# A change to a kernel

A Trainium2 kernel in raw Bass. Each change is traced through the code before it is run; then its result is given, and at the end why.

## The inputs

From the reference program:

~~~python
kernel_name = 'mk_gnn_preln_d4_gnn_r8_c9e156'
~~~

The reference program's inputs, by name, type and shape:

~~~text
x: float32 [6250, 64]
src: int32 [206250]
dst: int32 [206250]
edge_attr_8: float32 [206250, 8]
edge_type_16: int32 [206250]
edge_weight: float32 [206250]
L0_gnn_basis_msg_wt: float32 [64, 64, 16]
L0_gnn_basis_msg_bias: float32 [64, 16]
L0_gnn_basis_self_wt: float32 [64, 64, 16]
L0_gnn_basis_self_bias: float32 [64, 16]
L0_gnn_lin_comb: float32 [1, 16]
L1_gnn_weight: float32 [16, 64, 64]
L3_gnn_W_src: float32 [64, 64]
L3_gnn_b_src: float32 [64]
L3_gnn_W_tgt: float32 [64, 64]
L3_gnn_b_tgt: float32 [64]
L3_gnn_W_edge: float32 [64, 8]
L3_gnn_b_edge: float32 [64]
L3_gnn_W1: float32 [64, 192]
L3_gnn_b1: float32 [64]
L3_gnn_W2: float32 [32, 64]
L3_gnn_b2: float32 [32]
L3_gnn_W3: float32 [1, 32]
L3_gnn_b3: float32 [1]
~~~

## The kernel

This version passes the check below. Parts that the changes do not touch are left out, as marked.

~~~python
from contextlib import ExitStack
import concourse.bass as bass
from concourse import mybir
F32 = mybir.dt.float32
I32 = mybir.dt.int32
I16 = mybir.dt.int16
ALU = mybir.AluOpType
ACT = mybir.ActivationFunctionType
AX = mybir.AxisListType
P = 128
LN_EPS = 1e-5
L2_EPS = 1e-12
NEG_SLOPE = 0.01
G = 8
R = 4
def gnn_kernel(nc, x, src, dst, edge_attr, etype, eweight, msg_wt, msg_b, self_wt, self_b, lin, rel_w,
               W_src, b_src, W_tgt, b_tgt, W_edge, b_edge, W1, b1, W2, b2, W3, b3, out):
    N, D = x.shape
    E = src.shape[0]
    EA = edge_attr.shape[1]
    NREL = rel_w.shape[0]
    NBASE = msg_wt.shape[2]
    H2 = W2.shape[0]
    NODE_BLOCKS = -(-N // P)
    BG = 4
    NJ = -(-NODE_BLOCKS // BG)
    NB = NJ * BG
    NP = NB * P
    TILES = -(-E // P)
    assert NJ % 2 == 1 and NJ >= 5
    NC = -(-(TILES + NODE_BLOCKS - 1) // P)
    STEPS = NC * P
    assert STEPS % (G * R) == 0 and D == 64 and G * EA == 64 and H2 == 32
    NG = STEPS // G
    PAD_DST = NODE_BLOCKS * P - 1
    assert PAD_DST >= N
    DA = D + 1
    NH = 3
    assert NC % 2 == 1 and NC >= 5
    assert NB * P + P < 2 ** 15
    LN_SPLIT = 2 * BG
    RW = (4 + EA) * P + 1
    NT = G
    ACC_ROWS = NP + P
    EDGE = 2
    with ExitStack() as ctx:
        def sb(name, shape, dt=F32):
            return ctx.enter_context(nc.sbuf_tensor(name, shape, dt))
        def sem(name):
            return ctx.enter_context(nc.semaphore(name))
        def dram(name, shape, dt=F32):
            return nc.dram_tensor(name, shape, dt).ap()
        rec_d = dram("rec_d", (STEPS, RW), I32)
        start_d = dram("start_d", (STEPS,))
        blk_d = dram("blk_d", (STEPS,), I32)
        rel_d = dram("rel_d", (STEPS, P), I16)
        attr_s = dram("attr_s", (NG, P, G * EA))
        tab0 = dram("tab0", (NP, D))
        tab1 = dram("tab1", (NP, NREL * D))
        acc_d = [[dram(f"acc_d{m}_{t}", (ACC_ROWS, D)) for t in range(NT)] for m in range(NH)]
        src_d = dram("src_d", (STEPS, P), I16)
        tab3 = dram("tab3", (NP, 2 * D))
        X = sb("X", [P, NB * D])
        H = sb("H", [P, NB * DA])
        TMP = sb("TMP", [P, NB * D])
        AG = sb("AG", [P, NB * D])
        Xv = X[:].rearrange("p (b f) -> p b f", f=D)
        Hv = H[:].rearrange("p (b f) -> p b f", f=DA)[:, :, 0:D]
        Hone = H[:].rearrange("p (b f) -> p b f", f=DA)[:, :, D:DA]
        TMPv = TMP[:].rearrange("p (b f) -> p b f", f=D)
        AGv = AG[:].rearrange("p (b f) -> p b f", f=D)
        s1 = sb("s1", [P, NB])
        s2 = sb("s2", [P, NB])
        s3 = sb("s3", [P, NB])
        srcT = sb("srcT", [P, STEPS], I32)
        rowT = sb("rowT", [P, STEPS], I32)
        relT = sb("relT", [P, STEPS])
        wT = sb("wT", [P, STEPS])
        blkR = sb("blkR", [1, STEPS], I32)
        idx = sb("idx", [P, R, G], I32)
        gat = sb("gat", [P, R, G * 2 * D])
        S = sb("S", [P, 2, G, P])
        ST = sb("ST", [P, 2, G, P])
        attrG = sb("attrG", [P, R, G * EA])
# ... lines 85 to 94 left out
        TO = sb("TO", [P, BG * NREL * D])
        HS = sb("HS", [P, 2, BG * DA])
        HT = sb("HT", [DA, 2, BG * P])
# ... lines 98 to 107 left out
        WR = sb("WR", [D, NREL * D])
# ... lines 109 to 140 left out
        blkf = sb("blkf", [P, 1])
        blki = sb("blki", [P, 1], I32)
        fld = gat[:, 2, 0:4 * P]
        fld16 = gat[:, 2, 4 * P:5 * P].bitcast(I16).rearrange("p (t e) -> p t e", t=2)
        eo = gat[:, 3, :]
        ps = [ctx.enter_context(nc.psum_tensor(f"ps{i}", [P, 512], F32)) for i in range(8)]
        SEMS = """src_rows gathers_begun turns_begun zero_ok pool_const const_ok edges_in lin_in w_in w0_ok rel_in mlp_in mlp_const mlp_T mlp_Tc
            mlp_mm mlp_c web_in rec_out attr_out start_out start_in base_mm tcol_ok stair_f
            stair_T stair_e stair_out tiles_ok blk_in stair_done dve stair_d x_in ln_var ln_std ln_ok hs_ok
            hT_ps ht_ok proj_ps proj_mv nrm_in nrm_out tabs_zero hop_go hop_ST hop_M msg_ps msg_ok sum_ps rows_ok dup_ok sum_mv idx_ok mm_ok S_ok acc_ok
            esc_ok ST_ok aT_ps aT_ok pre_ps pre_ok h1_ps h1_sb h1_ok h2_ps h2_sb h2_ok e_ps ge_ok pass_ok out_in
            """.split()
        sems = {n: sem(n) for n in SEMS}
        gather_ok = [sem(f"gather_ok{r}") for r in range(R)]
        scat_ok = [sem(f"scat_ok{h}") for h in range(2)]
        rows_in = [sem(f"rows_in{r}") for r in range(R)]
        attr_in = [sem(f"attr_in{r}") for r in range(R)]
        tab_out = [sem(f"tab_out{h}") for h in range(2)]
        stair_g = [sem(f"stair_g{h}") for h in range(2)]
        sum_in = [sem(f"sum_in{h}") for h in range(2)]
        block = ctx.enter_context(nc.Block())
        s_ = sems
        FULL = E // STEPS
        REST = E - FULL * STEPS
        NFULL = N // P
        PZ = next(u for u in range(1, 64) if ACC_ROWS % (P * u) == 0 and ACC_ROWS // (P * u) <= G)
        NREST = N - NFULL * P
        TF = E // P
        EREST = (E - TF * P) * EA
        assert 0 < EREST and STEPS - TF - 1 <= P and P * EA <= 2 * G * D
        def wait(eng, semaphore, value):
            if not isinstance(value, int) or value > 0:
                eng.wait_ge(semaphore, value)
        def turns(eng, n, body):
            body(0)
            with eng.Fori(1, n - 1) as i:
                body(i)
            body(n - 1)
        def column_turns(eng, body):
            body(0, 0)
            with eng.Fori(0, (NC - 3) // 2) as i:
                for h in range(2):
                    body(i * 2 + (h + 1), 1 - h)
            body(NC - 2, 1)
            body(NC - 1, 0)
        @block.sync
        def _(sp):
# ... lines 188 to 197 left out
            sp.dma_start(linB[:], lin.to_broadcast([DA, NBASE])).then_inc(s_["w_in"], 16)
            sp.dma_start(WR[:].rearrange("i (r o) -> i r o", r=NREL), rel_w.rearrange("r i o -> i r o")).then_inc(s_["rel_in"], 16)
            col = lambda a: a.rearrange("(p u) -> p u", u=1)
            sp.wait_ge(s_["zero_ok"], 2)
# ... lines 202 to 221 left out
            sp.dma_start(rec_d.rearrange("(p c) j -> p c j", c=NC)[:, :, RW - 1:RW], q[:].bitcast(I32).rearrange("p (c u) -> p c u", u=1),
                         allow_slow_non_contiguous=True).then_inc(s_["rec_out"], 16)
            sp.wait_ge(s_["start_out"], 16)
            sp.dma_start(startB, start_d.rearrange("(u s) -> u s", u=1).to_broadcast([P, STEPS])).then_inc(s_["start_in"], 16)
            def tables(n, tab, width):
                hb = BG // 2
                def group(j):
                    for h in range(2):
                        sp.wait_ge(s_["proj_mv"], (n * NJ + j) * BG + (h + 1) * hb)
                        if not isinstance(j, int):
                            sp.sem_inc(s_["turns_begun"], 1)
                        sp.dma_start(tab.rearrange("(p b) f -> p b f", p=P)[:, bass.ds(j * BG + h * hb, hb), :],
                                     TO[:, h * hb * width:(h + 1) * hb * width].rearrange("p (b f) -> p b f", f=width)).then_inc(tab_out[h], 16)
                turns(sp, NJ, group)
            tables(0, tab0, D)
            with sp.Fori(0, NC) as c:
                sp.wait_ge(s_["stair_f"], c + 1)
                sp.dma_start(rel_d[bass.ds(c * P, P), :], fld16[:, 1, :]).then_inc(s_["stair_out"], 16)
                sp.dma_start(src_d[bass.ds(c * P, P), :], fld16[:, 0, :]).then_inc(s_["stair_out"], 16)
                sp.dma_start(blk_d[bass.ds(c * P, P)].rearrange("(p u) -> p u", u=1), blki[:]).then_inc(s_["stair_out"], 16)
                sp.wait_ge(s_["stair_e"], c + 1)
                sp.dma_start(attr_s[bass.ds(c * (P // G), P // G), :, :].rearrange("g p m -> p g m"),
# ... lines 244 to 252 left out
            for m in range(NH):
                for t in range(NT):
                    sp.wait_ge(s_["mm_ok"], R + 1 + (m * NT + t) * ((NG - 2 * R) // (NH * NT)))
                    sp.dma_start(acc_d[m][t].rearrange("(p u b) f -> p u (b f)", p=P, u=PZ),
                                 pre[:, 0, 0:ACC_ROWS * D // (P * PZ)].rearrange("p (v w) -> p v w", v=1).to_broadcast([P, PZ, ACC_ROWS * D // (P * PZ)])).then_inc(s_["tabs_zero"], 16)
            tables(1, tab1, NREL * D)
            for m in range(NH):
                sp.wait_ge(s_["hop_go"], 2 * m + 1)
                def rows(i):
                    for r in range(R):
                        g = i * R + r
                        wait(sp, s_["hop_M"], m * NG + g - R + 1)
                        for t, tab in enumerate((rel_d, src_d)):
                            sp.dma_start(raw[:, r, t, :], tab[bass.ds(g * G, G), :].rearrange("(u k) e -> u (k e)", u=1)
                                         .to_broadcast([P, G * P])).then_inc(rows_in[r], 16)
                turns(sp, NG // R, rows)
                for h in range(2):
                    sp.wait_ge(scat_ok[h], (m + 1) * NG * 16 * (G // 2))
                sp.wait_ge(s_["hop_go"], 2 * m + 2)
                for t in range(NT):
                    if t >= 2:
                        sp.wait_ge(s_["sum_mv"], m * NT + t - 1)
                    sp.dma_start((TMPv, TO[:, 0:NB * D].rearrange("p (b f) -> p b f", f=D))[t % 2],
                                 acc_d[m][t][0:NP, :].rearrange("(p b) f -> p b f", p=P)).then_inc(sum_in[t % 2], 16)
            tables(2, tab3, 2 * D)
            sp.wait_ge(s_["proj_mv"], 3 * NJ * BG)
            def edge_rows(i):
                for r in range(R):
                    g = i * R + r
                    wait(sp, s_["ST_ok"], g - R + 1)
                    sp.dma_start(raw[:, r, 0, :], rel_d[bass.ds(g * G, G), :].rearrange("(u k) e -> u (k e)", u=1)
                                 .to_broadcast([P, G * P])).then_inc(rows_in[r], 16)
                    wait(sp, s_["aT_ps"], g - R + 1)
                    sp.dma_start(attrG[:, r, :], attr_s[bass.ds(g, 1), :, :].rearrange("g p m -> (g p) m")).then_inc(attr_in[r], 16)
            for h in range(2):
                sp.wait_ge(tab_out[h], 48 * NJ)
            turns(sp, NG // R, edge_rows)
            sp.wait_ge(s_["pass_ok"], 1)
            sp.dma_start(out[0:NFULL * P, :].rearrange("(b p) f -> p b f", p=P), Xv[:, 0:NFULL, :]).then_inc(s_["out_in"], 16)
            sp.dma_start(out[NFULL * P:N, :], Xv[0:NREST, NFULL, :]).then_inc(s_["out_in"], 16)
            sp.wait_ge(s_["out_in"], 32)
        @block.gpsimd
        def _(pool):
# ... lines 296 to 306 left out
            def records(c, h):
                pool.wait_ge(s_["tcol_ok"], c + 1)
                if not isinstance(c, int):
                    pool.sem_inc(s_["gathers_begun"], 1)
                pool.indirect_dma_start(rec_buf[h][:, 0:RW].bitcast(I32), None, rec_d,
                                        bass.IndirectOffsetOnAxis(ap=tcol[:, h:h + 1], axis=0)).then_inc(stair_g[h], 16)
            column_turns(pool, records)
            def gathers(n, table, width):
                with pool.Fori(0, NG // R) as i:
                    for r in range(R):
                        pool.wait_ge(s_["idx_ok"], i * R + n * NG + r + 1)
                        pool.sem_inc(s_["gathers_begun"], 1)
                        for k in range(G):
                            pool.indirect_dma_start(gat[:, r, k * width:(k + 1) * width], None, table,
                                                    bass.IndirectOffsetOnAxis(ap=idx[:, r, k:k + 1], axis=0)).then_inc(gather_ok[r], 16)
            for h in range(2):
                pool.wait_ge(tab_out[h], 16 * NJ)
            pool.wait_ge(s_["attr_out"], 16 * NC)
            gathers(0, tab0, D)
            for h in range(2):
                pool.wait_ge(tab_out[h], 32 * NJ)
            gathers(1, tab1.rearrange("n (r f) -> (n r) f", f=D), D)
            pool.wait_ge(s_["tabs_zero"], 16 * NH * NT)
            for m in range(NH):
                def scatters(i):
                    for r in range(R):
# ... lines 333 to 336 left out
                        for k in range(G):
                            if k % (G // 2) == 0:
                                h = k // (G // 2)
                                wait(pool, scat_ok[h], (m * NG + g) * 16 * (G // 2))
                                if not isinstance(g, int):
                                    pool.sem_inc(s_["gathers_begun"], 1)
                            pool.indirect_dma_start(acc_d[m][k], bass.IndirectOffsetOnAxis(ap=idx[:, r, k:k + 1], axis=0),
                                                    gat[:, r, k * D:(k + 1) * D], None, compute_op=ALU.add).then_inc(scat_ok[k // (G // 2)], 16)
                turns(pool, NG // R, scatters)
            for h in range(2):
                pool.wait_ge(tab_out[h], 48 * NJ)
            gathers(EDGE, tab3, 2 * D)
        @block.scalar
        def _(act):
            parts = [0]
            def std(b0, b1):
                parts[0] += 1
                act.wait_ge(s_["ln_var"], parts[0])
                act.activation(s3[:, b0:b1], s2[:, b0:b1], ACT.Sqrt).then_inc(s_["ln_std"], 1)
            std(0, LN_SPLIT)
            std(LN_SPLIT, NB)
            act.wait_ge(s_["mlp_T"], 1)
            act.copy(W1t[:], ps[0][0:D, 0:4 * D]).then_inc(s_["mlp_Tc"], 1)
            act.copy(W2t[:], ps[1][:, 0:2 * H2])
            act.copy(W3t[:], ps[1][0:2 * H2, P:P + 2]).then_inc(s_["mlp_Tc"], 2)
            act.wait_ge(s_["mlp_mm"], 1)
            act.wait_ge(s_["zero_ok"], 2)
            act.copy(W4[:], ps[2][0:DA, 0:4 * D]).then_inc(s_["mlp_c"], 1)
            act.activation(b1c[:], ps[3][:, 0:1], ACT.Identity, bias=b1s[:, 0:1]).then_inc(s_["mlp_c"], 1)
            act.copy(We[:], ps[3][0:EA, D:2 * D]).then_inc(s_["mlp_c"], 1)
            def turn(n, ln_parts):
                def stage(j, q):
                    wait(act, s_["hT_ps"], n * NJ + j - 1)
                    act.copy(HS[:, q, :], H[:, bass.ds(j * (BG * DA), BG * DA)]).then_inc(s_["hs_ok"], 1)
                    act.wait_ge(s_["hT_ps"], n * NJ + j + 1)
                    wait(act, s_["proj_ps"], (n * NJ + j - 1) * BG)
                    act.copy(HT[:, q, :], ps[q][0:DA, :]).then_inc(s_["ht_ok"], 1)
                def move(j):
                    for b in range(BG):
                        if b % 2 == 0:
                            wait(act, tab_out[b // 2], (n * NJ + j) * 16)
                        act.wait_ge(s_["proj_ps"], (n * NJ + j) * BG + b + 1)
                        bank = 2 + 2 * (b % 2)
                        block_cols = bass.ds(j * (BG * D) + b * D, D)
                        if n == 0:
                            act.copy(TO[:, b * D:(b + 1) * D], ps[bank][:, 0:D])
                            ins = act.copy(AG[:, block_cols], ps[bank][:, D:2 * D])
                        elif n == 1:
                            act.copy(TO[:, b * NREL * D:b * NREL * D + 512], ps[bank][:])
                            ins = act.copy(TO[:, b * NREL * D + 512:(b + 1) * NREL * D], ps[bank + 1][:])
                        else:
                            act.copy(TO[:, b * 2 * D:(b + 1) * 2 * D], ps[bank][:, 0:2 * D])
                            act.copy(TMP[:, block_cols], ps[bank][:, 2 * D:3 * D])
                            ins = act.copy(AG[:, block_cols], ps[bank][:, 3 * D:4 * D])
                        ins.then_inc(s_["proj_mv"], 1)
                act.wait_ge(s_["ln_ok"], ln_parts - 1)
                stage(0, 0)
                stage(1, 1)
                move(0)
                if n > 0:
                    std(LN_SPLIT, NB)
                act.wait_ge(s_["ln_ok"], ln_parts)
                stage(2, 0)
                move(1)
                with act.Fori(1, (NJ - 1) // 2) as i:
                    for h in range(2):
                        stage(i * 2 + (h + 1), 1 - h)
                        move(i * 2 + h)
                move(NJ - 1)
            turn(0, 2)
            def attributes(c):
                act.wait_ge(s_["stair_T"], c + 1)
                wait(act, s_["attr_out"], c * 16)
                for hb in range(2):
                    o = eo.rearrange("p (s a) -> p a s", a=EA)[:, 4 * hb:4 * hb + 4, :]
                    ins = act.copy(o, ps[5 + hb][:].rearrange("p (a s) -> p a s", a=4))
                ins.then_inc(s_["stair_e"], 1)
            turns(act, NC, attributes)
            def indices(n, table):
                with act.Fori(0, NG // R) as i:
                    for r in range(R):
                        act.wait_ge(s_["mm_ok"], i * R + n * NG + r + 1)
                        act.copy(idx[:, r, :], table[:, bass.ds(i * (R * G) + r * G, G)]).then_inc(s_["idx_ok"], 1)
            act.wait_ge(s_["stair_done"], 1)
            indices(0, srcT)
            act.wait_ge(s_["nrm_in"], 1)
            act.activation(s3[:], s2[:], ACT.Sqrt).then_inc(s_["nrm_out"], 1)
            std(0, LN_SPLIT)
            turn(1, 4)
            indices(1, rowT)
            std(0, NB)
            for m in range(NH):
                def out_rows(i):
                    for r in range(R):
                        g = i * R + r
                        act.wait_ge(s_["sum_ps"], m * NG + g + 1)
                        for h in range(2):
                            wait(act, scat_ok[h], (m * NG + g - R + 1) * 16 * (G // 2))
                        act.copy(idx[:, r, :], rowT[:, bass.ds(g * G, G)])
                        act.copy(gat[:, r, 0:G * D], ps[2 + r % 2][:]).then_inc(s_["rows_ok"], 1)
                turns(act, NG // R, out_rows)
            std(0, LN_SPLIT)
            turn(2, 7)
            for r in range(R):
                act.wait_ge(s_["mm_ok"], EDGE * NG + r + 1)
                act.copy(idx[:, r, :], srcT[:, r * G:(r + 1) * G]).then_inc(s_["idx_ok"], 1)
            def attr_turn(g, h):
                act.wait_ge(s_["aT_ps"], g + 1)
                act.copy(attrT[:, h, :], ps[5 * h][0:G * EA, 0:P]).then_inc(s_["aT_ok"], 1)
            def edges(i):
                for r in range(R):
# ... lines 448 to 457 left out
                    act.wait_ge(s_["mm_ok"], g + (EDGE * NG + R))
                    act.copy(idx[:, q, :], srcT[:, bass.ds((g + (R - 1)) * G, G)]).then_inc(s_["idx_ok"], 1)
            attr_turn(0, 0)
            attr_turn(1, 1)
            turns(act, NG // R, edges)
        @block.tensor
        def _(pe):
# ... lines 465 to 472 left out
            pe.transpose(ps[2][0:DA, 2 * D:3 * D], At[:], ident[0:D, 0:D]).then_inc(s_["mlp_T"], 1)
            pe.wait_ge(s_["mlp_Tc"], 3)
            pe.matmul(ps[2][0:DA, D:2 * D], As[:], W1t[:, 0:D], start=True, stop=True)
            pe.matmul(ps[2][0:DA, 3 * D:4 * D], At[:], W1t[:, D:2 * D], start=True, stop=True)
            pe.matmul(ps[3][:, 0:1], W1t[:, 2 * D:4 * D], be[:], start=True, stop=True)
            pe.matmul(ps[3][0:EA, D:2 * D], Ae[:], W1t[:, 2 * D:3 * D], start=True, stop=True).then_inc(s_["mlp_mm"], 1)
            pe.wait_ge(s_["base_mm"], 1)
            pe.matmul(ps[7][:, 0:1], lower[:], tot[:], start=True, stop=True).then_inc(s_["base_mm"], 1)
            def project(n, w, width, k):
                def turn(j, q):
                    pe.wait_ge(s_["hs_ok"], n * NJ + j + 1)
                    wait(pe, s_["ht_ok"], n * NJ + j - 1)
                    for b in range(BG):
                        ins = pe.transpose(ps[q][0:DA, b * P:(b + 1) * P], HS[:, q, b * DA:(b + 1) * DA], ident[:])
                    ins.then_inc(s_["hT_ps"], 1)
                def products(j, q):
                    pe.wait_ge(s_["ht_ok"], n * NJ + j + 1)
                    for b in range(BG):
                        bank = 2 + 2 * (b % 2)
                        wait(pe, s_["proj_mv"], (n * NJ + j) * BG + b - 1)
                        for w0 in range(0, width, 512):
                            c = min(512, width - w0)
                            ins = pe.matmul(ps[bank + w0 // 512][:, 0:c], HT[0:k, q, b * P:(b + 1) * P], w[0:k, w0:w0 + c],
                                            start=True, stop=True)
                        ins.then_inc(s_["proj_ps"], 1)
                turn(0, 0)
                for j in (0, 1):
                    turn(j + 1, 1 - j)
                    products(j, j)
                with pe.Fori(1, (NJ - 1) // 2) as i:
                    for h in range(2):
                        turn(i * 2 + (h + 1), 1 - h)
                        products(i * 2 + h, h)
                products(NJ - 1, 0)
            def segment(n):
                def groups(i):
                    for r in range(R):
                        pe.wait_ge(gather_ok[r], i * (16 * G) + (n * (NG // R) + 1) * 16 * G)
                        pe.wait_ge(s_["S_ok"], i * R + n * NG + r + 1)
                        wait(pe, s_["acc_ok"], (i * R + n * NG + r - 1) * G)
                        for k in range(G):
                            ins = pe.matmul(ps[6 + r % 2][:, k * D:(k + 1) * D], S[:, r % 2, k, :], gat[:, r, k * D:(k + 1) * D],
                                            start=True, stop=True)
                        ins.then_inc(s_["mm_ok"], 1)
                turns(pe, NG // R, groups)
            pe.wait_ge(s_["mlp_c"], 3)
            pe.wait_ge(s_["w0_ok"], 1)
            project(0, W0, 2 * D, DA)
            pe.wait_ge(s_["proj_mv"], NJ * BG)
            def columns(c, h):
                pe.wait_ge(s_["stair_f"], c + 1)
                for f in range(4):
                    src_ap = fld[:, f * P:(f + 1) * P] if f != 2 else rec_buf[h][:, 2 * P:3 * P]
                    pe.transpose(ps[4][:, f * P:(f + 1) * P], src_ap, ident[:])
                wait(pe, s_["stair_e"], c)
                for a in range(EA):
                    ins = pe.transpose(ps[5 + a // 4][:, (a % 4) * P:(a % 4 + 1) * P],
                                       rec_buf[h][:, 4 * P:(4 + EA) * P].rearrange("p (e a) -> p a e", a=EA)[:, a, :], ident[:])
                ins.then_inc(s_["stair_T"], 1)
            column_turns(pe, columns)
            pe.wait_ge(s_["stair_e"], NC)
# ... lines 534 to 538 left out
            regs = [pe.alloc_register(f"pe_blk{k}") for k in range(G)]
            def spread(bank, g, h, attributes):
                pe.reg_load(regs, blkR[0:1, bass.ds(g * G, G)])
                cols = [pe.snap(x_, min_val=0, max_val=(NODE_BLOCKS - 1) * D) for x_ in regs]
                if attributes:
                    pe.matmul(ps[bank][:], attrT[:, h, :], Web[:].rearrange("p k f -> p (k f)"), start=True, stop=True)
                for k in range(G):
                    ins = pe.matmul(ps[bank][:, k * D:(k + 1) * D], ST[:, h, k, :], AG[:, bass.ds(cols[k], D)],
                                    start=not attributes, stop=True, skip_group_check=attributes)
                return ins
            for m in range(NH):
                def spread_next(g, h):
                    pe.wait_ge(s_["hop_ST"], m * NG + g + 1)
                    spread(h, g, h, False).then_inc(s_["msg_ps"], 1)
                def hops(i):
                    for r in range(R):
                        g, h = i * R + r, r % 2
                        if not (isinstance(g, int) and g == NG - 1):
                            spread_next(g + 1, 1 - h)
                        pe.wait_ge(s_["msg_ok"], m * NG + g + 1)
                        wait(pe, s_["rows_ok"], m * NG + g - 1)
                        for k in range(G):
                            ins = pe.matmul(ps[2 + h][:, k * D:(k + 1) * D], S[:, h, k, :], pre[:, h, k * D:(k + 1) * D],
                                            start=True, stop=True)
                        ins.then_inc(s_["sum_ps"], 1)
                spread_next(0, 0)
                turns(pe, NG // R, hops)
            project(2, W4, 4 * D, DA)
            pe.wait_ge(s_["web_in"], 16 * G)
            def attr_turn(g, i, r):
                pe.wait_ge(attr_in[r], (i + 1) * 16)
                if not isinstance(g, int):
                    pe.sem_inc(s_["turns_begun"], 1)
                pe.transpose(ps[5 * (r % 2)][0:G * EA, 0:P], attrG[:, r, :], ident[:]).then_inc(s_["aT_ps"], 1)
            def first_layer(g, h):
                pe.wait_ge(s_["ST_ok"], g + 1)
                pe.wait_ge(s_["aT_ok"], g + 1)
                spread(1, g, h, True).then_inc(s_["pre_ps"], 1)
            def third_layer(g):
                pe.wait_ge(s_["h2_ok"], g + 1)
                for k in range(G // 2):
                    ins = pe.matmul(ps[4][:, 2 * k:2 * k + 2], h2r[:, k * P:(k + 1) * P], W3t[:], start=True, stop=True)
                ins.then_inc(s_["e_ps"], 1)
            def segment_edges(g, r):
                h = r % 2
                pe.wait_ge(s_["ge_ok"], g + 1)
                pe.wait_ge(s_["acc_ok"], (EDGE * NG + g - 1) * G)
                for k in range(G):
                    ins = pe.matmul(ps[6 + h][:, k * D:(k + 1) * D], S[:, h, k, :], gat[:, r, k * 2 * D:k * 2 * D + D],
                                    start=True, stop=True)
                ins.then_inc(s_["mm_ok"], 1)
            def edges(i):
                for r in range(R):
# ... lines 592 to 596 left out
                    for k in range(G // 2):
                        ins = pe.transpose(ps[2][:, k * P:(k + 1) * P], pre[:, 0, k * P:(k + 1) * P], ident[:])
                    ins.then_inc(s_["h1_ps"], 1)
                    if not (isinstance(g, int) and g == 0):
                        third_layer(g - 1)
                    if not last:
                        first_layer(g + 1, (r + 1) % 2)
                    pe.wait_ge(s_["h1_ok"], g + 1)
                    pe.matmul(ps[3][0:2 * H2, :], W2t[:], h1r[:], start=True, stop=True).then_inc(s_["h2_ps"], 1)
                    if not (isinstance(g, int) and g == 0):
                        segment_edges(g - 1, (r - 1) % R)
# ... lines 608 to 614 left out
        def _(dve):
            steps = [0]
            def chain(ins):
                steps[0] += 1
                ins.then_inc(s_["dve"], 1)
                dve.wait_ge(s_["dve"], steps[0])
            def wide(a):
                return a[:].rearrange("p (b u) -> p b u", u=1).to_broadcast([P, NB, D])
# ... lines 623 to 641 left out
            def layernorm(*bounds):
                for b0, b1 in zip(bounds, bounds[1:]):
                    parts[0] += 1
                    xb, hb, tb = Xv[:, b0:b1], Hv[:, b0:b1], TMPv[:, b0:b1]
                    t1, t2, t3 = s1[:, b0:b1], s2[:, b0:b1], s3[:, b0:b1]
                    per_row = t1.rearrange("p (b u) -> p b u", u=1).to_broadcast([P, b1 - b0, D])
                    chain(dve.tensor_reduce(t1, xb, AX.X, ALU.add))
                    chain(dve.tensor_scalar(t1, t1, 1.0 / D, None, ALU.mult))
                    chain(dve.tensor_tensor(hb, xb, per_row, ALU.subtract))
                    chain(dve.tensor_tensor(tb, hb, hb, ALU.mult))
                    chain(dve.tensor_reduce(t2, tb, AX.X, ALU.add))
                    chain(dve.tensor_scalar(t2, t2, 1.0 / D, LN_EPS, ALU.mult, ALU.add))
                    dve.sem_inc(s_["ln_var"], 1)
                    dve.wait_ge(s_["ln_std"], parts[0])
                    chain(dve.reciprocal(t1, t3))
                    chain(dve.scalar_tensor_tensor(hb, hb, 0.0, per_row, ALU.max, ALU.mult))
                    dve.sem_inc(s_["ln_ok"], 1)
# ... lines 659 to 700 left out
            def tiles_of(c, h):
                dve.tensor_copy(tcol[:, h:h + 1], tile_i[:, bass.ds(c, 1)]).then_inc(s_["tcol_ok"], 1)
            def columns(c, h):
                if not (isinstance(c, int) and c == NC - 1):
                    tiles_of(c + 1, 1 - h)
                rec = rec_buf[h][:].bitcast(I32)
                dve.wait_ge(stair_g[h], (c + 2 - h) * 8)
                wait(dve, s_["stair_out"], c * 48)
                dve.tensor_tensor(blkf[:], rec_buf[h][:, RW - 1:RW], stepN[:, bass.ds(c, 1)], ALU.add)
                dve.tensor_copy(fld[:, 0:P], rec[:, 0:P])
# ... lines 711 to 716 left out
                dve.scalar_tensor_tensor(fld[:, 3 * P:4 * P], fld[:, 0:P], float(NREL), fld[:, 3 * P:4 * P],
                                         ALU.mult, ALU.add).then_inc(s_["stair_d"], 1)
                dve.wait_ge(s_["stair_d"], c * 3 + 2)
                dve.tensor_scalar(fld16[:, 1, :], fld[:, P:2 * P], nblk[:, 0:1], None, ALU.add)
                dve.tensor_scalar(fld[:, P:2 * P], fld[:, P:2 * P], nblk[:, 0:1], None, ALU.add).then_inc(s_["stair_f"], 1)
                dve.wait_ge(s_["stair_T"], c + 1)
                dve.tensor_copy(srcT[:, bass.ds(c * P, P)], ps[4][:, 0:P])
                dve.tensor_copy(relT[:, bass.ds(c * P, P)], ps[4][:, P:2 * P])
                dve.tensor_copy(wT[:, bass.ds(c * P, P)], ps[4][:, 2 * P:3 * P])
                dve.tensor_copy(rowT[:, bass.ds(c * P, P)], ps[4][:, 3 * P:4 * P]).then_inc(s_["stair_d"], 1)
                dve.wait_ge(s_["stair_d"], c * 3 + 3)
            tiles_of(0, 0)
            column_turns(dve, columns)
            dve.sem_inc(s_["stair_done"], 1)
            def steps_of(t, g, width=P):
                return t[:, bass.ds(g * G, G)].rearrange("p (k u) -> p k u", u=1).to_broadcast([P, G, width])
            def steps_of1(t):
                return t[:].rearrange("p (k u) -> p k u", u=1).to_broadcast([P, G, D])
            nview = iotaN[:].rearrange("p (u n) -> p u n", u=1).to_broadcast([P, G, P])
            def one_hot(n, g, h):
                wait(dve, s_["mm_ok"], n * NG + g + (R - 1))
                dve.tensor_tensor(S[:, h, :, :], steps_of(relT, g), nview, ALU.is_equal).then_inc(s_["S_ok"], 1)
            regs = [dve.alloc_register(f"dve_blk{k}") for k in range(G)]
            def accumulate(n, i, r, acc):
                dve.reg_load(regs, blkR[0:1, bass.ds(i * (R * G) + r * G, G)])
                cols = [dve.snap(x_, min_val=0, max_val=(NODE_BLOCKS - 1) * D) for x_ in regs]
                dve.wait_ge(s_["mm_ok"], i * R + (n * NG + r + R + 1))
                for k in range(G):
                    if isinstance(i, int) and n == 0 and (i * R + r) * G + k < 2:
                        pass
                    else:
                        dve.wait_ge(s_["acc_ok"], i * (R * G) + ((n * NG + r) * G + k - 1))
                    a = (acc, TMP)[k % 2][:, bass.ds(cols[k], D)]
                    dve.tensor_tensor(a, a, ps[6 + r % 2][:, k * D:(k + 1) * D], ALU.add).then_inc(s_["acc_ok"], 1)
            def finish(n, acc):
                dve.wait_ge(s_["acc_ok"], (n + 1) * NG * G)
                chain(dve.tensor_tensor(acc[:], acc[:], TMP[:], ALU.add))
            def message_pass(n, acc):
                chain(dve.memset(TMP[:], 0.0))
                one_hot(n, 0, 0)
                def groups(i):
                    for r in range(R):
                        g = i * R + r
                        if not (isinstance(g, int) and g == NG - 1):
                            one_hot(n, g + 1, (r + 1) % 2)
                        accumulate(n, i, r, acc)
                turns(dve, NG // R, groups)
                finish(n, acc)
# ... lines 765 to 776 left out
            layernorm(0, NB)
            dve.wait_ge(s_["tabs_zero"], 16 * NH * NT)
            chain(dve.tensor_copy(AGv, Hv))
            mask = lower[:].rearrange("p (u n) -> p u n", u=1).to_broadcast([P, G, P])
            for m in range(NH):
                dve.sem_inc(s_["hop_go"], 1)
                def spreader(g, i, r):
                    dve.wait_ge(rows_in[r], (m * (NG // R) + i + 1) * 32)
                    dve.tensor_scalar(ST[:, r % 2, :, :].rearrange("p k e -> p (k e)"), raw[:, r, 0, :], iotaP[:, 0:1], None,
                                      ALU.is_equal).then_inc(s_["hop_ST"], 1)
                def same_src(g, r):
                    wait(dve, s_["sum_ps"], m * NG + g - 1)
                    dve.tensor_tensor(S[:, r % 2, :, :], raw[:, r, 1, :].rearrange("p (k e) -> p k e", k=G), steps_of(srcT, g),
                                      ALU.is_equal).then_inc(s_["hop_M"], 1)
                def targets(g, h):
                    dve.wait_ge(s_["hop_M"], g + 1)
                    wait(dve, s_["dup_ok"], g * 4)
                    later = TMP[:, 0:G * P].rearrange("p (k e) -> p k e", k=G)
                    dve.tensor_tensor(later, S[:, h, :, :], mask, ALU.mult).then_inc(s_["dup_ok"], 1)
                    dve.tensor_scalar(away[:], srcT[:, bass.ds(g * G, G)], -1.0, junkP[:, 0:1], ALU.mult, ALU.add)
                    dve.wait_ge(s_["dup_ok"], g * 4 + 1)
                    dve.tensor_reduce(dups[:], later, AX.X, ALU.add).then_inc(s_["dup_ok"], 1)
                    dve.wait_ge(s_["dup_ok"], g * 4 + 2)
                    dve.scalar_tensor_tensor(away[:], dups[:], 0.5, away[:], ALU.is_gt, ALU.mult).then_inc(s_["dup_ok"], 1)
                    dve.wait_ge(s_["dup_ok"], g * 4 + 3)
                    dve.tensor_tensor(rowT[:, bass.ds(g * G, G)], away[:], srcT[:, bass.ds(g * G, G)], ALU.add).then_inc(s_["dup_ok"], 1)
                def weighted(g, r):
                    dve.wait_ge(s_["msg_ps"], m * NG + g + 1)
                    dve.tensor_tensor(pre[:, r % 2, :].rearrange("p (k f) -> p k f", f=D),
                                      ps[r % 2][:].rearrange("p (k f) -> p k f", f=D),
                                      steps_of(wT, g, D), ALU.mult).then_inc(s_["msg_ok"], 1)
                def ahead(g, r):
                    same_src(g, r)
                    if m == 0:
                        targets(g, r % 2)
                    weighted(g, r)
                def groups(i):
                    for r in range(R):
                        g = i * R + r
                        if not (isinstance(g, int) and g == NG - 1):
                            ahead(g + 1, (r + 1) % R)
                        if not (isinstance(g, int) and g >= NG - 2):
                            spreader(g + 2, i if r < R - 2 else i + 1, (r + 2) % R)
                spreader(0, 0, 0)
                ahead(0, 0)
                spreader(1, 0, 1)
                turns(dve, NG // R, groups)
                dve.wait_ge(s_["sum_ps"], (m + 1) * NG)
                dve.sem_inc(s_["hop_go"], 1)
                for t in range(NT):
                    dve.wait_ge(sum_in[t % 2], (m * (NT // 2) + t // 2 + 1) * 16)
                    part = (TMP[:], TO[:, 0:NB * D])[t % 2]
                    if t == 0:
                        chain(dve.tensor_copy(AG[:], part))
                    else:
                        chain(dve.tensor_tensor(AG[:], AG[:], part, ALU.add))
                    dve.sem_inc(s_["sum_mv"], 1)
                chain(dve.tensor_tensor(Hv, Hv, AGv, ALU.add))
            chain(dve.scalar_tensor_tensor(Xv, Hv, 0.25, Xv, ALU.mult, ALU.add))
            layernorm(0, LN_SPLIT, NB)
            def spreader(g, i, r):
                dve.wait_ge(rows_in[r], NH * (NG // R) * 32 + (i + 1) * 16)
                dve.tensor_scalar(ST[:, r % 2, :, :].rearrange("p k e -> p (k e)"), raw[:, r, 0, :], iotaP[:, 0:1], None,
                                  ALU.is_equal).then_inc(s_["ST_ok"], 1)
            def rows_of(r, part):
                return gat[:, r, :].rearrange("p (k f) -> p k f", f=2 * D)[:, :, part * D:(part + 1) * D]
            def first_layer(g, i, r):
                dve.wait_ge(s_["pre_ps"], g + 1)
                dve.wait_ge(gather_ok[r], i * (16 * G) + (EDGE * (NG // R) + 1) * 16 * G)
                dve.tensor_tensor(pre[:, 0, :].rearrange("p (k f) -> p k f", f=D), ps[1][:].rearrange("p (k f) -> p k f", f=D),
                                  rows_of(r, 1), ALU.add).then_inc(s_["pre_ok"], 1)
            def scale(g, r):
                dve.wait_ge(s_["e_ps"], g + 1)
                dve.tensor_scalar(esc[:], ps[4][:, 0:G], b3c[:, 0:1], 0.0, ALU.add, ALU.max).then_inc(s_["esc_ok"], 1)
                dve.wait_ge(s_["esc_ok"], g + 1)
                dve.tensor_tensor(rows_of(r, 0), rows_of(r, 0), steps_of1(esc), ALU.mult).then_inc(s_["ge_ok"], 1)
# ... lines 853 to 877 left out
_INS = ['x', 'src', 'dst', 'edge_attr_8', 'edge_type_16', 'edge_weight', 'L0_gnn_basis_msg_wt', 'L0_gnn_basis_msg_bias',
# ... lines 879 to 881 left out
def kernel(**inputs):
# ... lines 883 to 888 left out
    for name in _INS:
        a = _np.ascontiguousarray(inputs[name])
        arrays[f"in_{name}_dram"] = a
        args.append(nc.dram_tensor(f"in_{name}_dram", a.shape, _mybir.dt.from_np(a.dtype), kind="ExternalInput").ap())
    o = nc.dram_tensor("out_0_dram", inputs['x'].shape, _mybir.dt.float32, kind="ExternalOutput").ap()
# ... lines 894 to 897 left out
~~~

## The check

Each version is built for the chip and then run in the instruction-level simulator with its race detector on. The run must end, and the outputs must be finite and agree with the reference within bounds. A version can fail by a data race, a semaphore race, a deadlock, NaN or inf, wrong values, a read of memory that it has not written, or a refusal by the build. The simulator fills memory that was never written with NaN and refuses most reads of bytes that still belong to an earlier tile.

## Change 1, to the kernel above

~~~diff
--- before.py
+++ after.py
@@ -38,7 +38,7 @@
     NH = 3
     assert NC % 2 == 1 and NC >= 5
     assert NB * P + P < 2 ** 15
-    LN_SPLIT = 2 * BG
+    LN_SPLIT = 3 * BG
     RW = (4 + EA) * P + 1
     NT = G
     ACC_ROWS = NP + P
@@ -62,8 +62,9 @@
         tab3 = dram("tab3", (NP, 2 * D))
         X = sb("X", [P, NB * D])
         H = sb("H", [P, NB * DA])
-        TMP = sb("TMP", [P, NB * D])
-        AG = sb("AG", [P, NB * D])
+        pair = sb("pair", [P, 2, NB * D])
+        TMP = pair[:, 0, :]
+        AG = pair[:, 1, :]
         Xv = X[:].rearrange("p (b f) -> p b f", f=D)
         Hv = H[:].rearrange("p (b f) -> p b f", f=DA)[:, :, 0:D]
         Hone = H[:].rearrange("p (b f) -> p b f", f=DA)[:, :, D:DA]
@@ -156,8 +157,14 @@
         rows_in = [sem(f"rows_in{r}") for r in range(R)]
         attr_in = [sem(f"attr_in{r}") for r in range(R)]
         tab_out = [sem(f"tab_out{h}") for h in range(2)]
+        def has_nodes(j, b):
+            return not isinstance(j, int) or j * BG + b < NODE_BLOCKS
+        def blocks_done(j, b):
+            return BG - b if not has_nodes(j, b + 1) else 1
+        def sum_buf(t):
+            return AG if t == 0 else (TMP, gat[:].rearrange("p r f -> p (r f)")[:, 0:NB * D])[t % 2]
         stair_g = [sem(f"stair_g{h}") for h in range(2)]
-        sum_in = [sem(f"sum_in{h}") for h in range(2)]
+        sum_in = [sem(f"sum_in{h}") for h in range(3)]
         block = ctx.enter_context(nc.Block())
         s_ = sems
         FULL = E // STEPS
@@ -270,10 +277,10 @@
                     sp.wait_ge(scat_ok[h], (m + 1) * NG * 16 * (G // 2))
                 sp.wait_ge(s_["hop_go"], 2 * m + 2)
                 for t in range(NT):
-                    if t >= 2:
-                        sp.wait_ge(s_["sum_mv"], m * NT + t - 1)
-                    sp.dma_start((TMPv, TO[:, 0:NB * D].rearrange("p (b f) -> p b f", f=D))[t % 2],
-                                 acc_d[m][t][0:NP, :].rearrange("(p b) f -> p b f", p=P)).then_inc(sum_in[t % 2], 16)
+                    if t >= 3:
+                        sp.wait_ge(s_["sum_mv"], m * (NT - 1) + t - 2)
+                    sp.dma_start(sum_buf(t).rearrange("p (b f) -> p b f", f=D),
+                                 acc_d[m][t][0:NP, :].rearrange("(p b) f -> p b f", p=P)).then_inc(sum_in[min(t, 1 + t % 2)], 16)
             tables(2, tab3, 2 * D)
             sp.wait_ge(s_["proj_mv"], 3 * NJ * BG)
             def edge_rows(i):
@@ -368,40 +375,61 @@
                 def stage(j, q):
                     wait(act, s_["hT_ps"], n * NJ + j - 1)
                     act.copy(HS[:, q, :], H[:, bass.ds(j * (BG * DA), BG * DA)]).then_inc(s_["hs_ok"], 1)
+                def stationary(j, q):
                     act.wait_ge(s_["hT_ps"], n * NJ + j + 1)
                     wait(act, s_["proj_ps"], (n * NJ + j - 1) * BG)
                     act.copy(HT[:, q, :], ps[q][0:DA, :]).then_inc(s_["ht_ok"], 1)
+                def move_pair(j, u):
+                    if n != 1 or has_nodes(j, 2 * u):
+                        wait(act, tab_out[u], (n * NJ + j) * 16)
+                    if n == 1:
+                        for b in (2 * u, 2 * u + 1):
+                            if not has_nodes(j, b):
+                                continue
+                            act.wait_ge(s_["proj_ps"], (n * NJ + j) * BG + b + 1)
+                            for w in range(2):
+                                ins = act.copy(TO[:, b * NREL * D + w * 512:b * NREL * D + (w + 1) * 512], ps[2 + 2 * (b % 2) + w][:])
+                            ins.then_inc(s_["proj_mv"], blocks_done(j, b))
+                        return
+                    act.wait_ge(s_["proj_ps"], (n * NJ + j) * BG + 2 * u + 2)
+                    two = ps[2 + u][:, 0:2 * width].rearrange("p (b f) -> p b f", b=2)
+                    cols = bass.ds(j * (BG * D) + 2 * u * D, 2 * D)
+                    tw = width // 2
+                    act.copy(TO[:, 2 * u * tw:2 * (u + 1) * tw].rearrange("p (b f) -> p b f", b=2), two[:, :, 0:tw])
+                    if n == 0:
+                        ins = act.copy(AG[:, cols].rearrange("p (b f) -> p b f", b=2), two[:, :, tw:2 * tw])
+                    else:
+                        for t in range(2):
+                            ins = act.copy(pair[:, t, cols].rearrange("p (b f) -> p b f", b=2), two[:, :, tw + t * D:tw + (t + 1) * D])
+                    ins.then_inc(s_["proj_mv"], 2)
                 def move(j):
-                    for b in range(BG):
-                        if b % 2 == 0:
-                            wait(act, tab_out[b // 2], (n * NJ + j) * 16)
-                        act.wait_ge(s_["proj_ps"], (n * NJ + j) * BG + b + 1)
-                        bank = 2 + 2 * (b % 2)
-                        block_cols = bass.ds(j * (BG * D) + b * D, D)
-                        if n == 0:
-                            act.copy(TO[:, b * D:(b + 1) * D], ps[bank][:, 0:D])
-                            ins = act.copy(AG[:, block_cols], ps[bank][:, D:2 * D])
-                        elif n == 1:
-                            act.copy(TO[:, b * NREL * D:b * NREL * D + 512], ps[bank][:])
-                            ins = act.copy(TO[:, b * NREL * D + 512:(b + 1) * NREL * D], ps[bank + 1][:])
-                        else:
-                            act.copy(TO[:, b * 2 * D:(b + 1) * 2 * D], ps[bank][:, 0:2 * D])
-                            act.copy(TMP[:, block_cols], ps[bank][:, 2 * D:3 * D])
-                            ins = act.copy(AG[:, block_cols], ps[bank][:, 3 * D:4 * D])
-                        ins.then_inc(s_["proj_mv"], 1)
+                    move_pair(j, 0)
+                    move_pair(j, 1)
+                width = (2 * D, NREL * D, 4 * D)[n]
                 act.wait_ge(s_["ln_ok"], ln_parts - 1)
                 stage(0, 0)
                 stage(1, 1)
-                move(0)
+                stationary(0, 0)
+                stationary(1, 1)
+                stage(2, 0)
+                move_pair(0, 0)
                 if n > 0:
                     std(LN_SPLIT, NB)
+                move_pair(0, 1)
+                stationary(2, 0)
                 act.wait_ge(s_["ln_ok"], ln_parts)
-                stage(2, 0)
+                stage(3, 1)
                 move(1)
-                with act.Fori(1, (NJ - 1) // 2) as i:
+                stationary(3, 1)
+                stage(4, 0)
+                move(2)
+                with act.Fori(1, (NJ - 3) // 2) as i:
                     for h in range(2):
-                        stage(i * 2 + (h + 1), 1 - h)
-                        move(i * 2 + h)
+                        stationary(i * 2 + (h + 2), h)
+                        stage(i * 2 + (h + 3), 1 - h)
+                        move(i * 2 + (h + 1))
+                stationary(NJ - 1, 0)
+                move(NJ - 2)
                 move(NJ - 1)
             turn(0, 2)
             def attributes(c):
@@ -488,13 +516,19 @@
                 def products(j, q):
                     pe.wait_ge(s_["ht_ok"], n * NJ + j + 1)
                     for b in range(BG):
-                        bank = 2 + 2 * (b % 2)
-                        wait(pe, s_["proj_mv"], (n * NJ + j) * BG + b - 1)
-                        for w0 in range(0, width, 512):
-                            c = min(512, width - w0)
-                            ins = pe.matmul(ps[bank + w0 // 512][:, 0:c], HT[0:k, q, b * P:(b + 1) * P], w[0:k, w0:w0 + c],
-                                            start=True, stop=True)
-                        ins.then_inc(s_["proj_ps"], 1)
+                        if width <= 256:
+                            bank, c0 = 2 + b // 2, (b % 2) * width
+                            if b % 2 == 0:
+                                wait(pe, s_["proj_mv"], (n * NJ + j) * BG + b - 2)
+                            ins = pe.matmul(ps[bank][:, c0:c0 + width], HT[0:k, q, b * P:(b + 1) * P], w[0:k, :], start=True, stop=True)
+                        elif not has_nodes(j, b):
+                            continue
+                        else:
+                            wait(pe, s_["proj_mv"], (n * NJ + j) * BG + b - 1)
+                            for w0 in range(0, width, 512):
+                                ins = pe.matmul(ps[2 + 2 * (b % 2) + w0 // 512][:], HT[0:k, q, b * P:(b + 1) * P], w[0:k, w0:w0 + 512],
+                                                start=True, stop=True)
+                        ins.then_inc(s_["proj_ps"], blocks_done(j, b) if width > 256 else 1)
                 turn(0, 0)
                 for j in (0, 1):
                     turn(j + 1, 1 - j)
@@ -823,13 +857,12 @@
                 turns(dve, NG // R, groups)
                 dve.wait_ge(s_["sum_ps"], (m + 1) * NG)
                 dve.sem_inc(s_["hop_go"], 1)
-                for t in range(NT):
-                    dve.wait_ge(sum_in[t % 2], (m * (NT // 2) + t // 2 + 1) * 16)
-                    part = (TMP[:], TO[:, 0:NB * D])[t % 2]
-                    if t == 0:
-                        chain(dve.tensor_copy(AG[:], part))
-                    else:
-                        chain(dve.tensor_tensor(AG[:], AG[:], part, ALU.add))
+                dve.wait_ge(sum_in[0], (m + 1) * 16)
+                for t in range(1, NT):
+                    buf = 1 + t % 2
+                    loads = (NT - 1, NT // 2 - 1, NT // 2)[buf]
+                    dve.wait_ge(sum_in[buf], (m * loads + (t + 1) // 2 if buf == 2 else m * loads + t // 2) * 16)
+                    chain(dve.tensor_tensor(AG[:], AG[:], sum_buf(t), ALU.add))
                     dve.sem_inc(s_["sum_mv"], 1)
                 chain(dve.tensor_tensor(Hv, Hv, AGv, ALU.add))
             chain(dve.scalar_tensor_tensor(Xv, Hv, 0.25, Xv, ALU.mult, ALU.add))
~~~

### Trace

1. The hunks in order.
- `LN_SPLIT` goes from 8 to 12 blocks.
- `TMP` and `AG` become the two slices of one buffer `pair`.
- New helpers are `has_nodes`, `blocks_done` and `sum_buf`. `sum_in` grows to three semaphores.
- The SP hop-sum loads use `sum_buf(t)`, wait on `sum_mv` from t = 3, and increment `sum_in[min(t, 1 + t % 2)]`.
- The ACT `turn` is split into `stage`, `stationary` and `move_pair`, with a new order. It touches HS, HT, TO, `pair`, PSUM banks 0 to 5, `hs_ok`, `ht_ok`, `proj_mv` and `tab_out`.
- PE `products` packs two blocks per bank (banks 2 and 3) for widths up to 256, and skips empty blocks for width 1024.
- The DVE sum loop drops the copy for t = 0 and waits on `sum_in[0..2]` with new counts.

2. `pair`. Are the operands still well formed? `TMP = pair[:, 0, :]` is a [P, NB*D] access pattern, sliced and rearranged like `fld = gat[:, 2, 0:4 * P]` elsewhere. Partitions come from dim 0, and the total size is unchanged. In `move_pair` for n = 2, `pair[:, t, cols]` gives t = 0 to TMP and t = 1 to AG, matching PSUM columns 128..191 and 192..255 as before. This closes.

3. `LN_SPLIT = 12`. The first layernorm part covers groups 0, 1 and 2. ACT calls `stage(0, 0)`, `stage(1, 1)` and `stage(2, 0)` after `ln_ok >= ln_parts - 1`. `stage(3, 1)` follows `ln_ok >= ln_parts`, so each H block is finished before its copy. For n = 2, `move_pair(0, ..)` writes TMP blocks 0 to 3 while DVE's second part uses blocks 12 and up. These are disjoint.

4. Does the new ACT order cycle with PE? PE runs turn(0), turn(1), products(0), turn(2), products(1), turn(3), products(2).
- `stationary(1, 1)` waits `hT_ps >= 2`, which turn(1) supplies, needing only `hs_ok` 2.
- `stage(2, 0)` waits `hT_ps` 1.
- `move_pair(0, 0)` needs products(0) through b = 1, which needs `ht_ok` 1. That is already given.
- `stationary(2, 0)` needs `hT_ps` 3 and `proj_ps` 4. turn(2) comes after products(0), whose last wait for n = 1 is `proj_mv` 2, supplied by `move_pair(0, 0)`.
- `move(1)` needs products(1) with `ht_ok` 2.
- `stationary(3, 1)` needs `hT_ps` 4 from turn(3) after products(1), which `move(1)` frees.

For a middle trip, i = 1 and h = 0 gives stationary(4), stage(5), move(3), the same pattern. For NJ = 7 the loop runs i = 1 only, staging 5 and 6; the tail is stationary(6), move(5), move(6). Every group occurs once. No cycle here.

5. PSUM packing. For b = 0 of group j, PE waits `proj_mv >= 4j - 2`, meaning the first pair of j - 1 has left bank 2. For b = 2 it waits 4j, so the second pair has left bank 3. ACT reads a bank only after `proj_ps` reaches `2 * u + 2` in the group, meaning both matmuls are done. PE then writes the other bank. Two start/stop matmuls share a bank on disjoint columns and neither accumulates; the Trainium skill says `first_mm` clears bits, not data. Clean.

6. Skipped blocks at n = 1. In the last group with one real block, b = 0 gives `blocks_done = 4` on both `proj_ps` and `proj_mv`, so the totals stay 4 per group. With three real blocks the increments are 1, 1, 2. The SP thresholds +2 and +4 are met. The stale TO parts were written by earlier groups, so they hold data. This closes.

7. Sum buffers: who still uses them when the loads land? AG is read by PE's `spread`. SP waits `hop_go >= 2m + 2`, which DVE raises after `sum_ps >= (m + 1) * NG`, so those reads are over. gat is read by scatters, and SP waits both `scat_ok` totals first. gat holds 4 * 1024 = 4096 columns per partition; TO held 4 * NREL * D = 4096 with the 1024-wide table rows, so NB * D fits equally. The new t = 0 load into AG is waited on by `sum_in[0] >= (m + 1) * 16`. The buffers are safe; the semaphores remain.

8. Which semaphore does each load increment? The index is `min(t, 1 + t % 2)`:
- t = 0: min(0, 1) = 0
- t = 1: min(1, 2) = 1
- t = 2: min(2, 1) = 1
- t = 3: min(3, 2) = 2
- t = 4: 1
- t = 5: 2
- t = 6: 1
- t = 7: 2

So `sum_in[1]` receives t = 1, 2, 4, 6, and `sum_in[2]` receives t = 3, 5, 7.

9. Which does DVE wait for? With `buf = 1 + t % 2`, t = 1 gives buf = 2. `loads = (7, 3, 4)[2] = 4`, and the wait for m = 0 is `sum_in[2] >= (0 + (1 + 1) // 2) * 16 = 16`. The count 4 assumes t = 1, 3, 5, 7 on semaphore 2, but step 8 places t = 1 on semaphore 1. Does anything else raise `sum_in[2]` to 16? Only t = 3 can come first.

10. Does SP reach t = 3? It issues t = 0, 1 and 2 without a wait. At t = 3 the guard is `sp.wait_ge(s_["sum_mv"], m * (NT - 1) + t - 2)`, which is 1 for m = 0. `sum_mv` is raised only by `dve.sem_inc(s_["sum_mv"], 1)` at the end of a DVE trip, and the first trip is t = 1, which is itself stuck on `sum_in[2] >= 16`. DVE waits for load 3 and SP waits for sum 1. Neither can move, on any timing.

11. Could another failure come before this point? Hop 0 of the sum comes after turns 0 and 1 of the projection, which steps 3 to 6 closed. While stuck, the loads of t = 1 (gat) and t = 2 (TMP) go to different memory, and `sum_in[1]` has no waiter yet, so no race arises there. PE, ACT and Pool all come to wait on later work that DVE would have to supply. The elided lines are not needed: every printed use of `sum_in` is accounted for.

12. Forecast: the first hop's summation stalls with DVE on `sum_in[2]` and SP on `sum_mv`. This is certain on every schedule, and nothing met earlier competes with it. The run is expected to end in a deadlock.

Verdict before the run: it deadlocks (chance of passing: 3 in 100).

### Result

The version deadlocked.

~~~text
DeadlockException: Deadlock detected!
simulate(): machine quiescent with 6 timeline(s) still parked — deadlock:
  Core 0: DVE waits for SP, SP waits for DVE.
  The program has branches, so an instruction said to be still to come may never run.
  Core 0: DVE is stuck at I-11360 (TensorTensor, kernel.py:865): sum_in2 (Sem194) is 0 and must be >= 16. SP I-351 (DMACopy, kernel.py:282) would add 16, but SP is stuck at it; 8 more instructions would add to it.
  Core 0: SP is stuck at I-351 (DMACopy, kernel.py:282): sum_mv (Sem153) is 0 and must be >= 1. DVE I-11362 (EventSemaphore, just before kernel.py:865) would add 1, but comes 1 instruction after I-11360, where DVE is stuck; 20 more instructions would add to it.
  Core 0: PL is stuck at I-1373 (EventSemaphore, just before kernel.py:350): rows_ok (Sem151) is 208 and must be >= 209. ACT I-2842 (TensorCopy, kernel.py:464) would add 1, but comes 2 instructions after I-2840, where ACT is stuck; 23 more instructions would add to it.
  Core 0: PE is stuck at I-5152 (TensorLoad, kernel.py:575): hop_ST (Sem146) is 208 and must be >= 209. DVE I-11391 (TensorScalarPtr, kernel.py:819) would add 1, but comes 16 instructions after I-11360, where DVE is stuck; 23 more instructions would add to it.
  Core 0: ACT is stuck at I-2840 (EventSemaphore, just before kernel.py:463): sum_ps (Sem150) is 208 and must be >= 209. PE I-5308 (Matmult, kernel.py:595) would add 1, but comes 44 instructions after I-5152, where PE is stuck; 23 more instructions would add to it.
~~~

## Trying a fix

Steps 8 to 10 found this fault: `min(t, 1 + t % 2)` sends load t = 1 to `sum_in[1]`, so DVE sees `sum_in2` at 0, needing 16, while SP needs `sum_mv` at 1 before load 3. The repair tried here signals load 1 on `sum_in[2]`.

~~~diff
--- before.py
+++ after.py
@@ -281,5 +281,5 @@
                         sp.wait_ge(s_["sum_mv"], m * (NT - 1) + t - 2)
                     sp.dma_start(sum_buf(t).rearrange("p (b f) -> p b f", f=D),
-                                 acc_d[m][t][0:NP, :].rearrange("(p b) f -> p b f", p=P)).then_inc(sum_in[min(t, 1 + t % 2)], 16)
+                                 acc_d[m][t][0:NP, :].rearrange("(p b) f -> p b f", p=P)).then_inc(sum_in[0 if t == 0 else 1 + t % 2], 16)
             tables(2, tab3, 2 * D)
             sp.wait_ge(s_["proj_mv"], 3 * NJ * BG)
~~~

Load 0 keeps semaphore 0; loads 2, 4, 6 give three increments on semaphore 1 and loads 1, 3, 5, 7 give four on semaphore 2, exactly the DVE counts in every hop. The `sum_mv` guard orders each reuse of a buffer and semaphore after the previous wait and sum. The remaining risk is code that the deadlock hid: later hops, the packed projection for n = 2 and the edge pass. Its printed ranges and waits agree, so a pass is likely. Chance of passing: 93 in 100.

The patched version passed the check.

The run confirms that every hop sum, the projection for n = 2 and the edge pass end with right values in the simulator; the patched version was not run on a chip. The patch cures the fault and gives up no part of the change. One clause of the forecast is too wide: "orders each reuse". Within a hop `sum_mv` does that, but between hops `hop_go` and `scat_ok` do.

## Why change 1 failed

The deciding rule comes from the code: a wait whose only next supplier itself waits for an increment that the waiter makes after that wait never ends. Before the change both engines used one formula, `sum_in[t % 2]`, and SP's first wait came at t = 2 for the sum of t = 0, so each load reached the semaphore that DVE read. A chip would hang too, since the same two semaphore waits are in its program; not run there.

The trace in hindsight. Step 8 decided it by listing the index for every t, and steps 9 and 10 closed the cycle; their numbers hold. The failing run reached the first hop sum, which supports step 4 for projections 0 and 1. The patched version also ran the projection for n = 2, and it keeps the packing, the block skipping and the new buffers, which supports steps 5 to 7 in the simulator. No verdict step rested on left-out lines.

To carry over. When loads are redistributed over several semaphores by an index formula, tabulate the producer's index and the consumer's index for every trip, including the first few, and compare the totals with the counts the waits use.
